# A change to a kernel

A Trainium2 kernel in raw Bass. Each change is traced through the code before it is run; then its result is given, and at the end why.

## The inputs

From the reference program:

~~~python
kernel_name = 'mk_recurrent_d4_jaxref_r8_7c1c13'
~~~

The reference program's inputs, by name, type and shape:

~~~text
L0_attn_x: float32 [16, 256, 128]
L0_attn_Wq: float32 [128, 128]
L0_attn_bq: float32 [128]
L0_attn_Wk: float32 [128, 128]
L0_attn_bk: float32 [128]
L0_attn_Wv: float32 [128, 128]
L0_attn_bv: float32 [128]
L0_attn_Wo: float32 [128, 128]
L0_attn_bo: float32 [128]
L0_attn_relpos_table: float32 [64, 128]
L0_attn_ln_gamma: float32 [128]
L0_attn_ln_beta: float32 [128]
L0_attn_Wrk: float32 [128, 128]
L0_attn_brk: float32 [128]
L0_attn_Wrq: float32 [128, 128]
L0_attn_brq: float32 [128]
L0_ffn_W_exp: float32 [128, 512]
L0_ffn_b_exp: float32 [512]
L0_ffn_up_weights: float32 [9, 256, 2, 2]
L0_ffn_up_bias: float32 [512]
L0_ffn_down_weights: float32 [9, 256, 2, 2]
L0_ffn_W_con: float32 [512, 128]
L0_ffn_b_con: float32 [128]
L0_ffn_down_bias: float32 [128]
L1_attn_W_q: float32 [128, 128]
L1_attn_W_k: float32 [128, 128]
L1_attn_W_v: float32 [128, 128]
L1_ffn_slot_init: float32 [64, 128]
L1_ffn_w1: float32 [256, 64]
L1_ffn_b1: float32 [64]
L1_ffn_w2: float32 [64, 64]
L1_ffn_b2: float32 [64]
L1_ffn_tau: float32 [1]
L1_ffn_Wih: float32 [384, 128]
L1_ffn_Whh: float32 [384, 128]
L1_ffn_bih: float32 [384]
L1_ffn_bhh: float32 [384]
L1_ffn_wq: float32 [128, 32]
L1_ffn_bq: float32 [32]
L1_ffn_wk: float32 [128, 32]
L1_ffn_bk: float32 [32]
L1_ffn_wv: float32 [128, 128]
L1_ffn_bv: float32 [128]
L1_ffn_ln_g: float32 [128]
L1_ffn_ln_b: float32 [128]
L1_ffn_wvp: float32 [128, 128]
L1_ffn_bvp: float32 [128]
L1_ffn_wo: float32 [128, 128]
L1_ffn_bo: float32 [128]
L2_attn_qkv: float32 [128, 3, 16, 64]
L2_attn_out_w: float32 [16, 64, 128]
L2_attn_rpe_bias: float32 [16, 256]
L2_ffn_wq: float32 [128, 128]
L2_ffn_wk: float32 [128, 128]
L2_ffn_wv: float32 [128, 128]
L2_ffn_wp: float32 [128, 128]
L2_ffn_wo: float32 [128, 128]
L2_ffn_ln1_g: float32 [128]
L2_ffn_ln1_b: float32 [128]
L2_ffn_ln2_g: float32 [128]
L2_ffn_ln2_b: float32 [128]
L2_ffn_sel_w: float32 [128, 32]
L2_ffn_keys: float32 [32, 128, 128]
L2_ffn_values: float32 [32, 128, 128]
L3_attn_ln_g: float32 [128]
L3_attn_ln_b: float32 [128]
L3_attn_f_in_w: float32 [512, 128]
L3_attn_f_conv_w: float32 [256, 4]
L3_attn_f_conv_b: float32 [256]
L3_attn_f_xproj_w: float32 [96, 256]
L3_attn_f_dt_w: float32 [256, 64]
L3_attn_f_dt_b: float32 [256]
L3_attn_f_Alog: float32 [256, 16]
L3_attn_f_D: float32 [256]
L3_attn_f_out_w: float32 [128, 256]
L3_attn_b_in_w: float32 [512, 128]
L3_attn_b_conv_w: float32 [256, 4]
L3_attn_b_conv_b: float32 [256]
L3_attn_b_xproj_w: float32 [96, 256]
L3_attn_b_dt_w: float32 [256, 64]
L3_attn_b_dt_b: float32 [256]
L3_attn_b_Alog: float32 [256, 16]
L3_attn_b_D: float32 [256]
L3_attn_b_out_w: float32 [128, 256]
L3_ffn_router_w: float32 [128, 16]
L3_ffn_router_b: float32 [16]
L3_ffn_w_gate: float32 [16, 128, 176]
L3_ffn_w_up: float32 [16, 128, 176]
L3_ffn_w_down: float32 [16, 176, 128]
L3_ffn_sw_gate: float32 [128, 176]
L3_ffn_sw_up: float32 [128, 176]
L3_ffn_sw_down: float32 [176, 128]
~~~

## The kernel

This version passes the check below. Parts that the changes do not touch are left out, as marked.

~~~python
from contextlib import ExitStack
import numpy as np
import concourse.bass as bass
from concourse import mybir
F32 = mybir.dt.float32
U32 = mybir.dt.uint32
BF16 = mybir.dt.bfloat16
ALU = mybir.AluOpType
ACT = mybir.ActivationFunctionType
AX_X = mybir.AxisListType.X
P = 128
T = 256
NB = 16
H = 16
BANK = 512
LN_EPS = 1e-5
# ... lines 17 to 25 left out
    def sb(self, name, shape, dt=F32):
        return self.ctx.enter_context(self.nc.sbuf_tensor(f"{self.name}_{name}", shape, dt))
    def banks(self, name, n=1):
        return self.ctx.enter_context(self.nc.psum_tensor(f"{self.name}_{name}_psum", [P, n, BANK], F32))
    def sems(self, names):
        got = [self.ctx.enter_context(self.nc.semaphore(f"{self.name}_{n}")) for n in names.split()]
        self.nums += [s.num for s in got]
        return got[0] if len(got) == 1 else got
# ... lines 34 to 73 left out
    W = BANK
    N = x.shape[1] // W
# ... lines 76 to 87 left out
                         + (" " + beside["sems"] if beside else ""))
# ... lines 89 to 269 left out
def l0_attention(nc, c, d, tables, x, x_home, xn, s_out, scratch):
    WIN, HD, NG = 64, 8, 4
    NK = 3 * P
# ... lines 273 to 277 left out
    with Scope(nc, "a0") as s:
# ... lines 279 to 285 left out
        A, B = s.sb("A", [P, NG, 4, NK]), s.sb("B", [P, NG, 4, 320])
# ... lines 287 to 380 left out
        pj = s.banks("project", 1)
# ... lines 382 to 407 left out
        with nc.Block() as block:
# ... lines 409 to 531 left out
            def _(act):
# ... lines 533 to 560 left out
                def exps(k, g):
# ... lines 562 to 566 left out
                    for t in range(2):
                        act.wait_ge(logits, 8 * k + 2 * g + t + 1)
                        nc.scalar.activation(pr[:, k % 2, g, tile[t]], lg[:, k % 2, g, tile[t]], ACT.Exp, scale=-1.0,
                                             bias=nmax[:, k % 2, g, t:t + 1],
# ... lines 571 to 761 left out
def l0_ffn(nc, c, tables, xn, g_out):
# ... lines 763 to 765 left out
    with Scope(nc, "f0m") as s:
# ... lines 767 to 769 left out
        W = BANK
# ... lines 771 to 776 left out
        with nc.Block() as block:
# ... lines 778 to 806 left out
            def _(act):
                act.wait_ge(kept, 1)
                for k in range(NCH):
                    if k >= 2:
                        act.wait_ge(y_mm, k - 1)
                    for f in range(NF):
                        act.wait_ge(up_mm, NF * k + f + 1)
                        nc.scalar.activation(hid[:, k % 2, f, :], hp[:, f, :], ACT.Gelu,
                                             bias=bias_up[:, f:f + 1]).then_inc(acted, 1)
# ... lines 816 to 828 left out
def l2_attention(nc, c, d, vec, loads, ahead, beside, x, xn, s_out, g):
# ... lines 830 to 833 left out
    NK = 3 * P
    NSEQ = xn.shape[1] // T
    with Scope(nc, "a2") as s:
        wqkv = s.sb("wqkv", [P, 3, H * HD])
        wo = s.sb("wo", [P, NP2, P])
        bias = s.sb("bias", [P, H, NK])
# ... lines 840 to 843 left out
        with Scope(nc, "a2t") as t:
# ... lines 845 to 867 left out
            gate_and_norm(nc, c, x, xn, s_out, g, gate=True, again=(g, vec[:, 0:1], vec[:, 1:2]), loads=loads, ahead=ahead,
                          beside={"sems": "rpe_in zeroed padded summed ready rows_out bias_in " + beside["sems"],
# ... lines 870 to 886 left out
        NS = NSEQ * ND
# ... lines 888 to 893 left out
        def beside(p):
# ... lines 895 to 906 left out
        with nc.Block() as block:
            @block.tensor
            def _(pe):
# ... lines 910 to 952 left out
                def weigh(p):
# ... lines 954 to 958 left out
                    for q in range(2):
                        for kt in range(2):
                            for i in range(2):
                                o = ob[HD * i:HD * i + HD, 0, q * T + kt * P:(q + 1) * T]
                                col = HD * (2 * (2 * r + q) + i)
                                ins = nc.tensor.matmul(o, v[:, b % 2, kt, col:col + HD],
                                                       pt[:, (4 * p + 2 * q + i) % NPT, turned[kt]], start=kt == 0, stop=kt == 1,
                                                       skip_group_check=True)
# ... lines 967 to 980 left out
            def _(act):
# ... lines 982 to 993 left out
                def exps(p, i):
# ... lines 995 to 997 left out
                    for t in range(2):
                        q = 2 * i + t
                        act.wait_ge(logits, 8 * p + q + 1)
                        nc.scalar.activation(pr[:, h % NPR, tile[t]], lg[:, h % NL, tile[t]], ACT.Exp, scale=-1.0,
                                             bias=nmax[:, p % NST, q:q + 1],
# ... lines 1003 to 1099 left out
def relative_attention(nc, c, tables, src, xa, out):
# ... lines 1101 to 1104 left out
    with Scope(nc, "r2") as s:
# ... lines 1106 to 1127 left out
        def beside(p):
# ... lines 1129 to 1131 left out
        with nc.Block() as block:
            @block.tensor
            def _(pe):
# ... lines 1135 to 1195 left out
                def add_position(k, i):
                    pe.wait_ge(g_ready, 2 * k + i + 1)
                    for t in range(2):
                        for half in range(2):
                            for a in range(2):
                                r = slice(64 * a, 64 * a + 64)
                                ins = mm(lb[:, 2 * i + a, t * T:(t + 1) * T], g_[r, k % NGB, i, half, t * P:(t + 1) * P],
                                         key_trig[r, half, :], start=False, stop=t == 1 and half == 1, tile_position=(64 * a, 0),
                                         skip_group_check=True)
# ... lines 1205 to 1215 left out
                def weigh(k):
# ... lines 1217 to 1222 left out
                    for kt in range(2):
                        for g in range(4):
                            ins = mm(ob[rows(g), 0, 0:T], v[:, b % 2, 4 * kt + g, 32 * j:32 * j + 32], pt[:, k % 2, g, kt, :],
                                     start=j == 0 and kt == 0, stop=j == 3 and kt == 1, tile_position=(0, 32 * g),
                                     skip_group_check=True)
# ... lines 1228 to 1257 left out
            def _(act):
                def keep(what, b):
                    if what == "qk":
# ... lines 1261 to 1263 left out
                        nc.scalar.activation(qs[:], zb[:, 0, 0:T], ACT.Copy, scale=float(HD) ** -0.5).then_inc(q_sb, 1)
                    elif what == "v":
# ... lines 1266 to 1268 left out
                        nc.scalar.activation(v[:, b % 2, :, :].rearrange("p a (j e) -> p a j e", e=40)[:, :, :, 0:HD],
                                             zb[:, 1, 0:T].rearrange("p (a j e) -> p a j e", a=8, j=NG),
                                             ACT.Copy).then_inc(v_sb, 1)
                def keep_o(b):
# ... lines 1273 to 1275 left out
                    nc.scalar.activation(o_raw[:], ob[:, 0, 0:T], ACT.Copy).then_inc(o_sb, 1)
                def exps(k, g):
# ... lines 1278 to 1283 left out
                    for t in range(2):
                        nc.scalar.activation(pr[:, k % 2, g, t, :], lb[:, g, t * T:(t + 1) * T], ACT.Exp,
                                             bias=nmax[:, k % 2, g, t:t + 1],
                                             accum_out=sums[:, b % 2, t, h:h + 1]).then_inc(probs, 1)
                def turn(k, g):
# ... lines 1289 to 1291 left out
                    nc.scalar.activation(pt[:, k % 2, g, :, :].rearrange("p k t -> p (k t)"), tb[:, 0, :],
                                         ACT.Copy).then_inc(pt_lo, 1)
# ... lines 1294 to 1399 left out
def relu_experts(nc, c, d, weights, src, x2, out):
    E, TOPK, W = 32, 4, BANK
    NCH, NT = x2.shape[1] // W, W // P
# ... lines 1403 to 1405 left out
    with Scope(nc, "m2") as s:
        gate_rows = nc.dram_tensor("m2_gate_rows", (E, x2.shape[1]), F32).ap()
        spread = s.sb("gate_spread", [P, NG, GE, W])
        sel, rest, gate = (s.sb(n, [P, 2, NT, E]) for n in ("scores", "not_chosen", "gate"))
# ... lines 1410 to 1416 left out
        (sel_mm, scored, topped, top_cut, replaced, marked, gated, gate_mm, gate_kept, rows_out, h_mm, h_gated, o_mm, added,
         *spread_in) = s.sems("sel_mm scored topped top_cut replaced marked gated gate_mm gate_kept rows_out h_mm h_gated o_mm "
# ... lines 1419 to 1421 left out
        with nc.Block() as block:
            @block.tensor
            def _(pe):
                mm = nc.tensor.matmul
                def score(k):
                    if k:
                        pe.wait_ge(scored, k)
                    for t in range(NT):
                        n = k * W + t * P
                        ins = mm(sc[:, 0, t * E:(t + 1) * E], x2[:, n:n + P], selw[:], start=True, stop=True,
                                 skip_group_check=True)
# ... lines 1433 to 1463 left out
            def _(act):
                for k in range(NCH):
# ... lines 1466 to 1473 left out
                    nc.scalar.activation(gate_t[:, k % 2, :], tb[:, 0, 0:P], ACT.Copy).then_inc(gate_kept, 1)
            @block.vector
            def _(dve):
                def choose(k):
# ... lines 1478 to 1489 left out
                    nc.vector.tensor_tensor(gate[:, h, :, :], rest[:, h, :, :], sel[:, h, :, :], ALU.not_equal).then_inc(marked, 1)
                    dve.wait_ge(marked, k + 1)
                    nc.vector.tensor_tensor(gate[:, h, :, :], gate[:, h, :, :], sel[:, h, :, :], ALU.mult).then_inc(gated, 1)
# ... lines 1493 to 1514 left out
            def _(sp):
                def put_rows(k):
                    sp.wait_ge(gate_kept, k + 1)
                    for t in range(NT):
                        n = k * W + t * P
                        sp.dma_start(gate_rows[:, n:n + P], gate_t[E * t:E * (t + 1), k % 2, :]).then_inc(rows_out, 16)
                def spread_gates(g):
# ... lines 1522 to 1526 left out
                    sp.dma_start(spread[:, g % NG, :, :], gate_rows[e:e + GE, cols(k)].unsqueeze(0).broadcast_to(
                        [P, GE, W])).then_inc(spread_in[g % NG], 16)
# ... lines 1529 to 1534 left out
def l3_attention(nc, c, d, router, route, x_res, xn, s_out, spare):
    DI, NS, DR, KC = 256, 16, 64, 4
    NK, TC, W2 = DI // P, T // P, 2 * T
    NPAIR, NLOW = NS // 2, DR + 2 * NS
# ... lines 1539 to 1552 stand in the diff
        E, TOPK, CAP, PER, NT = route.E, route.TOPK, route.CAP, route.PER, route.NT
        rw, rb = s.sb("router_w", [P, E]), s.sb("router_b", [P, E])
# ... lines 1555 to 1561 stand in the diff
                      (w["D"][:], column(d[x + "_D"])), (w["out"][:], d[x + "_out_wT"].rearrange("(c p) k -> p c k", p=P))]
        dA = s.sb("dA", [P, NDA, 2, NK, 2, T])
        def two(name, shape, dt=F32):
            return [s.sb(f"{name}{i}", shape, dt) for i in range(2)]
        dt, dtu = two("dt", [P, NK, W2]), two("dt_u", [P, NK, W2])
        zs = two("silu_z", [P, 2, TC * DI])
        dtuT = two("dt_u_turned", [P, 2, TC, DI])
# ... lines 1569 to 1579 left out
        keep, from_row, dest = s.sb("keep", [P, NT, TOPK]), s.sb("from_row", [P, NT, TOPK]), s.sb("dest", [P, NT, TOPK])
        zero = s.sb("zero", [P, P])
        nowhere_i, nowhere = s.sb("nowhere_i", [P, E, PER], mybir.dt.int32), s.sb("nowhere", [P, E, PER])
        def load_weights(sp, weights_in, *_):
# ... lines 1584 to 1594 stand in the diff
                nc.scalar.activation(w["A"][:], w["A"][:], ACT.Exp).then_inc(A_exp, 1)
        def negate_A(dve, weights_in, A_exp, log_mm):
            dve.wait_ge(A_exp, 2)
            for w in W:
                nc.vector.tensor_scalar(w["A"][:], w["A"][:], -1.0, None, ALU.mult)
            dve.wait_ge(log_mm, 1)
            nc.vector.tensor_tensor(probs, table(rt[:, 0, :]), rb[:].unsqueeze(1).broadcast_to([P, NT, E]), ALU.add)
        def router_logits(pe, k, weights_in, A_exp, log_mm):
            if k == 0:
                pe.wait_ge(weights_in, 16 * len(pairs))
            for n in range(4 * k, 4 * k + 4):
                ins = nc.tensor.matmul(rt[:, 0, n * E:(n + 1) * E], xn[:, n * P:(n + 1) * P], rw[:], start=True, stop=True,
                                       skip_group_check=True)
            if n == NT - 1:
                ins.then_inc(log_mm, 1)
# ... lines 1610 to 1613 left out
            nc.gpsimd.iota(ints[:, E:], pattern=[[P * TOPK, NT], [1, TOPK]], base=E * CAP, channel_multiplier=TOPK)
            for i in range(NDA):
                nc.gpsimd.memset(dA[:, i, :, :, :, 0:1], 0.0)
        with Scope(nc, "a3r") as r:
# ... lines 1618 to 1624 stand in the diff
        u, ud = s.sb("u", [P, NK, W2]), s.sb("u_D", [P, NK, W2])
        ex = s.sb("exp", [P, NK, W2])
        low = s.sb("dt_B_C", [DR + 2 * NS, W2])
        Bt = two("B_turned", [P, NPAIR, 2 * TC, 2])
        diag = s.sb("B_diag", [P, NDIAG, 2 * TC, 2, P])
        h = s.sb("h", [P, NH, 2, T])
        Cs = spare[:, 0:NCS * W2].rearrange("p (r n t) -> p r n t", r=NCS, n=2)
        yzd = s.sb("yz", [P, NK, W2])
        db = s.banks("dBu", 4)
        yT = s.banks("y", 2)
        pj = s.banks("pj", 2)
        NG4 = NT // 4
        FIRST_CLEAR = 8
        (cleared, tokens_lo, tokens_hi, turned_mm, lo_taken, hi_taken, step, exped, picked, count_mm, counted,
         indexed) = s.sems("cleared tokens_lo tokens_hi turned_mm lo_taken hi_taken step exped picked count_mm counted "
                           "indexed")
# ... lines 1641 to 1650 stand in the diff
            return a.rearrange("p (s t) -> p s t", s=2)
        LAST = UNITS * STEPS - 1
        with nc.Block() as block:
            @block.tensor
            def _(pe):
# ... lines 1656 to 1678 stand in the diff
                            to = (q * TC + tc) * P
                            ins = mm(pj[:, k, to:to + P], src, c["ident"][:], start=True, stop=True, is_transpose=True)
                    ins.then_inc(yzd_mm, 1)
                def low_proj(N):
                    if N >= 2:
                        pe.wait_ge(yzd_sb, 2 * (N - 2) + 1)
                    pe.wait_ge(u_act, 2 * N + 2)
                    for k in range(NK):
                        ins = mm(pj[0:DR + 2 * NS, 0, :], W[N % 2]["xp"][:, k, :], u[:, k, :], start=k == 0, stop=k == NK - 1)
# ... lines 1688 to 1696 left out
                def dt_proj(N, k):
# ... lines 1698 to 1701 left out
                    mm(pj[:, k, :], W[N % 2]["dt"][:, k * P:(k + 1) * P], low[0:DR, :], start=True, stop=True).then_inc(dt_mm, 1)
                def out_proj(V):
                    if V + 2 < UNITS:
                        pe.wait_ge(dt_raw, 4 * (V + 2) + 2)
                    pe.wait_ge(yzd_sb, 2 * V + 2)
                    for k in range(NK):
                        ins = mm(pj[:, 0, :], W[V % 2]["out"][:, k, :], yzd[:, k, :], start=k == 0, stop=k == NK - 1)
# ... lines 1709 to 1732 left out
                def drive(g, second):
                    U, j = g // STEPS, g % STEPS
# ... lines 1735 to 1737 left out
                    else:
                        if j == 0:
                            pe.wait_ge(dtuT_sb, 2 * U + 2)
# ... lines 1741 to 1743 left out
                    for tc in range(TC):
                        for half in range(2):
# ... lines 1746 to 1748 left out
                            ins = mm(dst[:, :, tc * P + HALF * half:tc * P + HALF * (half + 1)],
                                     dtuT[U % 2][rows, q, tc, k * P:(k + 1) * P], diag[rows, M % NDIAG, q * TC + tc, :, rows],
                                     start=True, stop=True, tile_position=(HALF * half, 0), skip_group_check=True)
                            if tc == TC - 1:
                                ins.then_inc(dbu_mm if second else half_mm, 1)
                def sum_states(g):
                    U, j = g // STEPS, g % STEPS
                    m, q = j // 2, j % 2
                    if m == 0:
                        if U:
                            pe.wait_ge(gated, 2 * (U - 1) + q + 1)
                        else:
                            pe.wait_ge(counted, 1)
                        pe.wait_ge(ud_sb, 2 * U + 2)
                        for tc in range(TC):
                            for k in range(NK):
                                mm(yT[:, q, tc * DI + k * P:tc * DI + (k + 1) * P],
                                   ud[:, k, q * T + tc * P:q * T + (tc + 1) * P], c["ident"][:], start=tc == k == 0,
                                   stop=False, is_transpose=True, skip_group_check=True)
                    for k in range(NK):
                        pe.wait_ge((hc_dve, hc_pool)[k], g + 1)
                        for n in range(2):
                            for tc in range(TC):
                                ins = mm(yT[:, q, tc * DI + k * P:tc * DI + (k + 1) * P],
                                         h[:, (NK * g + k) % NH, n, tc * P:(tc + 1) * P], c["ident"][:], start=False,
                                         stop=m == NPAIR - 1 and n == 1, is_transpose=True, skip_group_check=True)
# ... lines 1775 to 1784 left out
                    flat = both.rearrange("p t e -> p (t e)")
                    mm(yT[:, 0, :], c["earlier"][:], flat, start=True, stop=True)
                    mm(yT[:, 1, :], c["ones"][:], flat, start=True, stop=True).then_inc(count_mm, 1)
# ... lines 1788 to 1794 stand in the diff
                turn_b(0)
                dt_proj(0, 0)
                dt_proj(0, 1)
# ... lines 1798 to 1804 left out
                for g in range(LAST + 1):
                    U, j = g // STEPS, g % STEPS
                    N, V = U + 1, U - 1
                    drive(g, True)
# ... lines 1809 to 1819 stand in the diff
                        if j in (11, 12):
                            z_proj(N, j - 11)
# ... lines 1822 to 1827 stand in the diff
                        if j == 10:
                            out_proj(V)
                    if g >= LAG:
                        sum_states(g - LAG)
                for g in range(LAST + 1 - LAG, LAST + 1):
                    sum_states(g)
                turn_back(UNITS - 1, 0)
                turn_back(UNITS - 1, 1)
                out_proj(UNITS - 1)
            @block.scalar
            def _(act):
                ac = nc.scalar.activation
                def reverse(N):
# ... lines 1841 to 1851 stand in the diff
                        act.wait_ge(y_mm, (N - 1) * STEPS + 2)
                    ac(ud[:, k, :], u[:, k, :], ACT.Copy, scale=W[N % 2]["D"][:, k:k + 1]).then_inc(ud_sb, 1)
                def silu_z(U):
                    act.wait_ge(z_raw, 2 * U + 2)
                    ac(zs[U % 2][:], zs[U % 2][:], ACT.Silu).then_inc(z_sb, 1)
                def take_turned(V, k):
                    act.wait_ge(yzd_mm, 2 * V + k + 1)
                    if V:
                        act.wait_ge(out_mm, V)
                    src = by_seq(pj[:, k, :])
                    ac(by_seq(yzd[:, k, :]), src[:, :, ::-1] if V % 2 else src, ACT.Copy).then_inc(yzd_sb, 1)
                def take_low(N):
# ... lines 1864 to 1867 left out
                    ac(low[:], pj[0:DR + 2 * NS, 0, :], ACT.Copy).then_inc(low_sb, 1)
                def take_b(N):
                    act.wait_ge(b_mm, N + 1)
                    ac(Bt[N % 2][:].rearrange("p m q n -> p q m n"),
                       pj[:, 1, 0:2 * TC * NLOW].rearrange("p (q e) -> p q e", q=2 * TC)[:, :, DR:DR + NS].rearrange(
                           "p q (m n) -> p q m n", n=2), ACT.Copy).then_inc(b_sb, 1)
                def take_dt(N, k):
# ... lines 1875 to 1879 left out
                    bias = W[N % 2]["dtb"][:, k:k + 1]
                    ac(ex[:, k, :], pj[:, k, :], ACT.Abs, bias=bias).then_inc(dt_raw, 1)
                    ac(dt[N % 2][:, k, :], pj[:, k, :], ACT.Relu, bias=bias).then_inc(dt_raw, 1)
                def log_dt(N):
                    act.wait_ge(dt_raw, 4 * N + 4)
                    ac(ex[:], ex[:], ACT.Exp, scale=-1.0).then_inc(dt_exp, 1)
                    act.wait_ge(dt_exp, N + 1)
                    ac(ex[:], ex[:], ACT.Ln, bias=c["ones"][:, 0:1]).then_inc(dt_log, 1)
                def take_dtu(N, q):
                    act.wait_ge(dtuT_mm, 2 * N + q + 1)
                    ac(dtuT[N % 2][:, q, :, :].rearrange("p c e -> p (c e)"), pj[:, q, :], ACT.Copy).then_inc(dtuT_sb, 1)
                def take_z(N, q):
# ... lines 1892 to 1894 left out
                    ac(zs[N % 2][:, q, :], pj[:, 1 - q, :], ACT.Copy).then_inc(z_raw, 1)
                def decay(M, k):
                    U, m = M // NPAIR, M % NPAIR
                    if m == 0:
                        act.wait_ge(dt_sb, 2 * U + k + 1)
                    if M >= NDA:
                        act.wait_ge(scanned, 4 * (M - NDA + 1))
                    for n in range(2):
                        ins = ac(dA[:, M % NDA, :, k, n, 1:], by_seq(dt[U % 2][:, k, :])[:, :, 1:], ACT.Exp,
                                 scale=W[U % 2]["A"][:, k, 2 * m + n:2 * m + n + 1])
                    ins.then_inc(dA_sb, 1)
                def take_tokens(m):
                    act.wait_ge(turned_mm, m + 1)
                    ac(h[:, m, :, :].rearrange("p n t -> p (n t)"), db[:, m, :], ACT.Copy).then_inc(lo_taken, 1)
                take_tokens(0)
                take_tokens(1)
                act.wait_ge(step, 2)
# ... lines 1912 to 1917 stand in the diff
                take_b(0)
                take_dt(0, 0)
                take_dt(0, 1)
                log_dt(0)
                reverse(1)
# ... lines 1923 to 1928 left out
                times_D(0, 0)
                times_D(0, 1)
# ... lines 1931 to 1933 left out
                for g in range(LAST + 1):
                    U, j = g // STEPS, g % STEPS
                    N, V = U + 1, U - 1
                    if N < UNITS and j == 13:
                        take_dtu(N, 0)
# ... lines 1939 to 1964 stand in the diff
                take_turned(UNITS - 1, 1)
            @block.sync
            def _(sp):
                def store(N):
                    sp.wait_ge(low_sb, N + 1)
                    sp.dma_start(scratch[N % 2].rearrange("q n t -> n q t"), by_seq(low[DR + NS:, :])).then_inc(bc_st, 16)
                    sp.wait_ge(bc_st, 16 * (N + 1))
                def read_c(g):
                    U, m, q = g // STEPS, g % STEPS // 2, g % 2
                    if g >= NCS:
                        sp.wait_ge(hc_dve, g - NCS + 1)
                        sp.wait_ge(hc_pool, g - NCS + 1)
                    rows = scratch[U % 2, q:q + 1, 2 * m:2 * m + 2, :]
                    sp.dma_start(Cs[:, g % NCS, :, :], rows.broadcast_to([P, 2, T])).then_inc(c_rd[g % NCS], 16)
# ... lines 1979 to 1983 left out
                def clear(e):
                    rows = route.slots(route.x_rows, e)
                    sp.dma_start(rows[:, :, 0:P], zero[:].unsqueeze(1).broadcast_to([P, PER, P])).then_inc(cleared, 16)
# ... lines 1987 to 1989 left out
                    sp.dma_start(rows, zero[:].unsqueeze(1).broadcast_to([P, n, P])).then_inc(cleared, 16)
                put_tokens(0)
                store(0)
                for g in range(LAST + 1):
                    U, j = g // STEPS, g % STEPS
# ... lines 1995 to 1999 left out
                    if j == 12 and U + 1 < UNITS:
                        store(U + 1)
                sp.wait_ge(cleared, 16 * 3 * E)
            @block.gpsimd
            def _(pool):
                tt = nc.gpsimd.tensor_tensor
                def spread_diagonal(M):
                    U, m = M // NPAIR, M % NPAIR
                    pool.wait_ge(b_sb, U + 1)
                    if M >= NDIAG:
                        pool.wait_ge(dbu_mm, 4 * (M - NDIAG + 1))
                    src = Bt[U % 2][:, m, :, :].rearrange("p q (n o) -> p (q n) o", o=1)
                    nc.gpsimd.affine_select(out=diag[:, M % NDIAG, :, :, :].rearrange("p q n t -> p (q n) t"),
                                            in_=src.broadcast_to([P, 4 * TC, P]), compare_op=ALU.is_equal, fill=0.0, base=0,
                                            pattern=[[0, 4 * TC], [-1, P]], channel_multiplier=1).then_inc(diag_sb, 1)
                def times_c(g):
                    pool.wait_ge(c_rd[g % NCS], 16 * (g // NCS + 1))
# ... lines 2017 to 2022 stand in the diff
                def times_u(N, k):
                    pool.wait_ge(dt_sb, 2 * N + k + 1)
                    if N == 1 and k == 0:
                        pool.wait_ge(indexed, 1)
                    if N >= 2:
# ... lines 2028 to 2033 stand in the diff
                spread_diagonal(0)
                spread_diagonal(1)
# ... lines 2036 to 2051 stand in the diff
                reduce = nc.vector.tensor_reduce
                link = Link(dve, step)
                def per_tile(v):
                    return v.unsqueeze(2).broadcast_to([P, NT, E])
                def per_expert(v):
                    return v.unsqueeze(1).broadcast_to([P, NT, E])
# ... lines 2058 to 2080 left out
                def place():
                    gate = route.gate
# ... lines 2083 to 2085 left out
                    for k in range(TOPK):
                        link(tt(gate[:, :, k], best[:, k, :], inv[:], ALU.mult))
# ... lines 2088 to 2105 left out
                    link(tt(gate[:], gate[:], keep[:], ALU.mult))
# ... lines 2107 to 2123 left out
                def times_c(g):
                    dve.wait_ge(c_rd[g % NCS], 16 * (g // NCS + 1))
                    dve.wait_ge(scanned, NK * g + 1)
                    r = NK * g % NH
                    tt(h[:, r, :, :], h[:, r, :, :], Cs[:, g % NCS, :, :], ALU.mult).then_inc(hc_dve, 1)
                def gate(V, q):
                    dve.wait_ge(y_mm, V * STEPS + STEPS - 1 + q)
                    dve.wait_ge(z_sb, V + 1)
                    tt(zs[V % 2][:, q, :], yT[:, q, :], zs[V % 2][:, q, :], ALU.mult).then_inc(gated, 1)
                def finish_out(V):
                    dve.wait_ge(out_mm, V + 1)
                    if V % 2:
                        dve.wait_ge(summed, V)
                    tt(s_out[:, cols(V)], (xn, s_out)[V % 2][:, cols(V)], pj[:, 0, :], ALU.add).then_inc(summed, 1)
                pick()
                for m in range(4, NG4):
                    take_tokens(m)
                place()
# ... lines 2142 to 2155 stand in the diff
        s.barrier()
class Route:
    def __init__(self, nc, s, tokens):
        self.E, self.TOPK = 16, 2
# ... lines 2160 to 2162 left out
        self.gate, self.dest_u = s.sb("gate", [P, self.NT, self.TOPK]), s.sb("dest", [P, self.NT, self.TOPK], U32)
# ... lines 2164 to 2173 left out
def l3_ffn(nc, c, d, route, xn, g_out):
    E, TOPK, PER, NT = route.E, route.TOPK, route.PER, route.NT
# ... lines 2176 to 2179 left out
    with Scope(nc, "f3") as s:
# ... lines 2181 to 2190 left out
        tr, gp, upp, op = s.banks("turned", 2), s.banks("gate", 2), s.banks("up", 2), s.banks("o", 2)
        (turn_mm, turn_sb, g_mm, u_mm, silued, hidden, o_mm, o_sb, weighed, combined, back_mm, added, id_made, id_sb, goal_sb, x_in,
         shared_in, loaded) = s.sems(
            "turn_mm turn_sb g_mm u_mm silued hidden o_mm o_sb weighed combined back_mm added id_made id_sb goal_sb x_in "
            "shared_in loaded")
        rows_in = [s.sems(f"rows_in{m}") for m in range(QUADS)]
        y_in = [s.sems(f"y_in{m}") for m in range(QUADS)]
        sent = [s.sems(f"sent{i}") for i in range(NSENT)]
        y_out = [s.sems(f"y_out{i}") for i in range(NX)]
# ... lines 2200 to 2204 left out
        with nc.Block() as block:
# ... lines 2206 to 2275 left out
            def _(act):
                def turn(i):
                    n, q = chunks[i][2], i - NSH
                    act.wait_ge(turn_mm, q + 1)
                    if q >= NXT:
                        act.wait_ge(u_mm, i - NXT + 1)
                    nc.scalar.activation(xeT[:, q % NXT, 0:n * P], tr[:, q % 2, 0:n * P], ACT.Copy).then_inc(turn_sb, 1)
                for i in range(NCH):
# ... lines 2284 to 2291 left out
                    nc.scalar.activation(sg[:, i % NH, :, 0:w], gp[0:FH, i % 2, 0:2 * w].rearrange("p (a t) -> p a t", a=2),
                                         ACT.Silu).then_inc(silued, 1)
                for n in range(NT):
# ... lines 2295 to 2298 left out
                    nc.scalar.activation(acc[:, n % NG, :], two[:, n, 0, 0:P], ACT.Copy,
                                         scale=route.gate[:, n, 0:1]).then_inc(weighed, 1)
# ... lines 2301 to 2322 left out
            def _(dve):
                tt, stt = nc.vector.tensor_tensor, nc.vector.scalar_tensor_tensor
                def hide(i):
                    w = chunks[i][2] * P
                    dve.wait_ge(silued, i + 1)
                    dve.wait_ge(u_mm, i + 1)
# ... lines 2329 to 2413 left out
def l1_layer(nc, c, da, d, x, xn, s_out, g_out):
    SL, DQ = 64, 32
    W2 = 2 * T
# ... lines 2417 to 2420 left out
    with Scope(nc, "l1") as s:
        W = s.sb("W_kqv", [P, 3, P])
# ... lines 2423 to 2458 left out
        gate_and_norm(nc, c, x, xn, s_out, g_out, gate=True, ahead=loads,
                      beside={"sems": "ones_set zeros_set selected", "pool": constants})
        m8 = s.sb("top8", [P, 2, 4, 8])
        ex, rep, sel, am = (s.sb(n, [P, 2, 4, SL]) for n in ("exps", "replaced", "chosen", "alpha_raw"))
# ... lines 2463 to 2476 left out
        LB, A, B = (4, 5), (2, 3), (6, 7)
# ... lines 2478 to 2532 left out
        with nc.Block() as block:
            @block.tensor
            def _(pe):
# ... lines 2536 to 2571 left out
                def gather_slots(p):
                    pe.wait_ge(alphaed, p + 1)
                    pe.wait_ge(xt_sb, p + 1)
                    for t in range(2):
                        for i in range(2):
                            ins = mm(ps[SL * i:SL * (i + 1), B[p // PH], p % PH * P:(p % PH + 1) * P], al[:, p % 3, 2 * t + i, :],
                                     xt[:, p, 2 * i + t, :], start=t == 0, stop=t == 1, tile_position=(0, SL * i),
                                     skip_group_check=True)
# ... lines 2580 to 2761 left out
            def _(act):
# ... lines 2763 to 2791 left out
                def take_qk(H):
                    act.wait_ge(q_mm, H + 1)
                    ac(qS[H][0:DQ, :], ps[0:DQ, A[H], :], ACT.Identity, bias=bqk[:, 0:1],
                       scale=float(DQ) ** -0.5).then_inc(q_sb, 1)
# ... lines 2796 to 2830 left out
                def finish_g(H, grp):
                    act.wait_ge(out_mm, 2 * (2 * H + grp + 1))
                    act.wait_ge(feat_mm, 1)
                    ac(out_pairs(g_out, H, grp, 0), ps[:, OUT[H][grp][0], :].rearrange("p (r n) -> p r n", r=2), ACT.Identity,
                       bias=vec[:, 4:5]).then_inc(g_act, 1)
                def finish_s(p):
                    act.wait_ge(qb_mm, p + 1)
                    act.wait_ge(feat_sb, 1)
                    for i in range(2):
                        n = 2 * p + i
                        ac(s_out[:, n * T:(n + 1) * T], ps[:, p % 2, i * T:(i + 1) * T], ACT.Copy,
                           scale=feat[:, n:n + 1]).then_inc(s_act, 1)
# ... lines 2843 to 2938 left out
            def _(dve):
# ... lines 2940 to 2976 left out
                def scale(H):
# ... lines 2978 to 3122 left out
            {"sems": "filled lower selected", "pool": constants, "vector_last": head_mask})
def third_layer(nc, c, da, d, x, xn, s, g):
    E = 32
    with Scope(nc, "f2") as f:
        vec = f.sb("vectors", [P, 4])
        tables, ahead, beside = relative_tables(f, d)
# ... lines 3129 to 3151 left out
        gate_and_norm(nc, c, x, xn, s, g, gate=True, norm=False, out=out)
# ... lines 3153 to 3169 left out
~~~

## The check

Each version is built for the chip and then run in the instruction-level simulator with its race detector on. The run must end, and the outputs must be finite and agree with the reference within bounds. A version can fail by a data race, a semaphore race, a deadlock, NaN or inf, wrong values, a read of memory that it has not written, or a refusal by the build. The simulator fills memory that was never written with NaN and refuses most reads of bytes that still belong to an earlier tile.

## Change 1, to the kernel above

~~~diff
--- before.py
+++ after.py
@@ -1539,14 +1539,14 @@
     STEPS = 2 * NPAIR
     UNITS = xn.shape[1] // W2 * 2
     NH, NDA, NDIAG, NCS, AHEAD = 8, 4, 3, 6, 3
-    LAG = 2
+    LAG = 3
     DIRS = ("f", "b")
     HALF = P // 2
     normed = s_out
     with Scope(nc, "a3") as s:
         vec = s.sb("vectors", [P, 2])
         scratch = nc.dram_tensor("a3_b_c_rows", (2, 2, NS, T), F32).ap()
-        W = [{"in": s.sb(f"{x}_in", [P, 2 * DI]), "conv": s.sb(f"{x}_conv", [P, KC, DI]), "cb": s.sb(f"{x}_cb", [P, NK]),
+        W = [{"in": s.sb(f"{x}_in", [P, 2 * DI]), "conv": s.sb(f"{x}_conv", [P, NK, KC]), "cb": s.sb(f"{x}_cb", [P, NK]),
               "xp": s.sb(f"{x}_xproj", [P, NK, DR + 2 * NS]), "dt": s.sb(f"{x}_dt", [DR, DI]),
               "dtb": s.sb(f"{x}_dtb", [P, NK]), "A": s.sb(f"{x}_A", [P, NK, NS]), "D": s.sb(f"{x}_D", [P, NK]),
               "out": s.sb(f"{x}_out", [P, NK, P])} for x in DIRS]
@@ -1555,7 +1555,7 @@
         pairs = [(rw[:], router["router_w"]),
                  (rb[:], router["router_b"].rearrange("(a n) -> a n", a=1).broadcast_to([P, E]))]
         for x, w in zip(DIRS, W):
-            pairs += [(w["in"][:], d[x + "_in_wT"]), (w["conv"][:], d[x + "_conv_wT"].rearrange("(o k) e -> o k e", o=1).broadcast_to([P, KC, DI])),
+            pairs += [(w["in"][:], d[x + "_in_wT"]), (w["conv"][:], d[x + "_conv_wT"].rearrange("k (c p) -> p c k", p=P)),
                       (w["cb"][:], column(d[x + "_conv_b"])),
                       (w["xp"][:], d[x + "_xproj_wT"].rearrange("(c p) k -> p c k", p=P)), (w["dt"][:], d[x + "_dt_wT"]),
                       (w["dtb"][:], column(d[x + "_dt_b"])), (w["A"][:], d[x + "_Alog"].rearrange("(c p) k -> p c k", p=P)),
@@ -1584,11 +1584,6 @@
             for dst, src in pairs:
                 sp.dma_start(dst, src, allow_slow_non_contiguous=True).then_inc(weights_in, 16)
             sp.wait_ge(weights_in, 16 * len(pairs))
-        def fold_conv(dve, weights_in, *_):
-            dve.wait_ge(weights_in, 16 * len(pairs))
-            for w in W:
-                for i in range(KC):
-                    nc.vector.tensor_tensor(w["conv"][:, i, :], w["conv"][:, i, :], w["in"][:, 0:DI], ALU.mult)
         def exp_A(act, weights_in, A_exp, *_):
             act.wait_ge(weights_in, 16 * len(pairs))
             for w in W:
@@ -1618,7 +1613,7 @@
             rt = r.banks("router", 2)
             gate_and_norm(nc, c, x_res, xn, s_out, spare, gate=True, again=(normed, vec[:, 0:1], vec[:, 1:2]),
                           loads=[(vec[:, i:i + 1], column(d[v])) for i, v in enumerate(("ln_g", "ln_b"))],
-                          beside={"sems": "weights_in A_exp log_mm", "sync": load_weights, "vector_between": fold_conv,
+                          beside={"sems": "weights_in A_exp log_mm", "sync": load_weights,
                                   "scalar": exp_A, "vector_last": negate_A, "pool": constants, "var": rt,
                                   "tensor": router_logits})
         tx = s.sb("x_reversed", [P, W2])
@@ -1641,10 +1636,10 @@
         c_rd = [s.sems(f"c_rd{i}") for i in range(NCS)]
         (u_mm, z_mm, low_mm, b_mm, dt_mm, dtuT_mm, half_mm, dbu_mm, y_mm, yzd_mm, out_mm, tx_sb, u_act, z_raw, z_sb, low_sb, b_sb,
          dt_raw, dt_exp, dt_log, dtuT_sb, yzd_sb, dA_sb, bc_st, scanned, hc_dve, gated, summed, diag_sb, dt_sb, dtu_sb,
-         hc_pool, ud_sb) = s.sems(
+         hc_pool, ud_sb, u_raw, conv_sb) = s.sems(
             "u_mm z_mm low_mm b_mm dt_mm dtuT_mm half_mm dbu_mm y_mm yzd_mm out_mm tx_sb u_act z_raw z_sb low_sb b_sb "
             "dt_raw dt_exp dt_log dtuT_sb yzd_sb dA_sb bc_st scanned hc_dve gated summed diag_sb dt_sb dtu_sb "
-            "hc_pool ud_sb")
+            "hc_pool ud_sb u_raw conv_sb")
         def cols(U):
             return slice(U // 2 * W2, (U // 2 + 1) * W2)
         def by_seq(a):
@@ -1656,23 +1651,17 @@
                 mm = nc.tensor.matmul
                 def source(N):
                     return (normed[:, cols(N)], tx[:])[N % 2]
-                def u_proj(N, k, taps):
-                    if taps[0] == KC - 1:
-                        if N:
-                            pe.wait_ge(dtuT_sb, 2 * (N - 1) + k + 1)
-                        if k == 0 and N % 2:
-                            pe.wait_ge(tx_sb, N // 2 + 1)
-                    for i in taps:
-                        sh = KC - 1 - i
-                        ins = mm(by_seq(pj[:, k, :])[:, :, sh:], W[N % 2]["conv"][:, i, k * P:(k + 1) * P],
-                                 by_seq(source(N))[:, :, 0:T - sh], start=sh == 0, stop=i == 0, skip_group_check=True)
-                    if taps[-1] == 0:
-                        ins.then_inc(u_mm, 1)
+                def u_in(N, k):
+                    if N:
+                        pe.wait_ge(dtuT_sb, 2 * (N - 1) + k + 1)
+                    if k == 0 and N % 2:
+                        pe.wait_ge(tx_sb, N // 2 + 1)
+                    mm(pj[:, k, :], W[N % 2]["in"][:, k * P:(k + 1) * P], source(N), start=True, stop=True).then_inc(u_mm, 1)
                 def turn_back(V, k):
                     if k == 0:
                         pe.wait_ge(gated, 2 * V + 2)
                         if V + 2 < UNITS:
-                            pe.wait_ge(u_act, 2 * (V + 2) + 2)
+                            pe.wait_ge(u_raw, 4 * (V + 2) + 4)
                     for q in range(2):
                         for tc in range(TC):
                             src = zs[V % 2][:, q, tc * DI + k * P:tc * DI + (k + 1) * P]
@@ -1788,7 +1777,7 @@
                 for m in range(4):
                     turn_tokens(m)
                 for k in range(NK):
-                    u_proj(0, k, (3, 2, 1, 0))
+                    u_in(0, k)
                 for m in range(4, NG4):
                     turn_tokens(m)
                 low_proj(0)
@@ -1809,11 +1798,12 @@
                     if g < LAST:
                         drive(g + 1, False)
                     if N < UNITS:
-                        if j in (0, 1, 2, 3):
-                            u_proj(N, j // 2, ((3, 2), (1, 0))[j % 2])
-                        if j == 6:
+                        if g == 0:
+                            u_in(N, 0)
+                            u_in(N, 1)
+                        if j == 7:
                             low_proj(N)
-                        if j == 7:
+                        if j == 8:
                             turn_b(N)
                         if j in (8, 9):
                             dt_proj(N, j - 8)
@@ -1822,6 +1812,9 @@
                         if j == 13:
                             turn_dtu(N, 0)
                             turn_dtu(N, 1)
+                    if U + 2 < UNITS and j == 14:
+                        u_in(U + 2, 0)
+                        u_in(U + 2, 1)
                     if V >= 0:
                         if j in (5, 6):
                             turn_back(V, j - 5)
@@ -1841,11 +1834,17 @@
                     if N >= 3:
                         act.wait_ge(z_mm, 2 * (N - 2) + 2)
                     ac(by_seq(tx[:]), by_seq(normed[:, cols(N)])[:, :, ::-1], ACT.Copy).then_inc(tx_sb, 1)
-                def silu_u(N, k):
+                def take_u(N, k):
                     act.wait_ge(u_mm, 2 * N + k + 1)
                     if N:
+                        act.wait_ge(dt_sb, 2 * N)
                         act.wait_ge(dtu_sb, 2 * N)
-                    ac(u[:, k, :], pj[:, k, :], ACT.Silu, bias=W[N % 2]["cb"][:, k:k + 1]).then_inc(u_act, 1)
+                        act.wait_ge(ud_sb, 2 * N)
+                    ac(ex[:, k, :], pj[:, k, :], ACT.Copy).then_inc(u_raw, 1)
+                    ac(u[:, k, :], pj[:, k, :], ACT.Copy, scale=W[N % 2]["conv"][:, k, KC - 1:KC]).then_inc(u_raw, 1)
+                def silu_u(N, k):
+                    act.wait_ge(conv_sb, (KC - 1) * (2 * N + k + 1))
+                    ac(u[:, k, :], u[:, k, :], ACT.Silu, bias=W[N % 2]["cb"][:, k:k + 1]).then_inc(u_act, 1)
                 def times_D(N, k):
                     act.wait_ge(u_act, 2 * N + k + 1)
                     if N:
@@ -1912,6 +1911,8 @@
                 ac(probs, probs, ACT.Exp).then_inc(exped, 1)
                 take_tokens(2)
                 take_tokens(3)
+                take_u(0, 0)
+                take_u(0, 1)
                 silu_u(0, 0)
                 silu_u(0, 1)
                 take_low(0)
@@ -1939,26 +1940,32 @@
                         take_dtu(N, 1)
                     if g // 2 + AHEAD < UNITS * NPAIR:
                         decay(g // 2 + AHEAD, j % 2)
-                    if j == 4:
+                    if j == 5:
                         silu_z(U)
                     if N < UNITS:
-                        if j == 4:
+                        if g == 0:
+                            take_u(N, 0)
+                            take_u(N, 1)
+                        if j == 5:
                             silu_u(N, 0)
                             silu_u(N, 1)
-                        if j == 6:
+                        if j == 7:
                             take_low(N)
-                        if j == 7:
+                        if j == 8:
                             take_b(N)
-                        if j in (14, 15):
-                            times_D(N, j - 14)
+                        if j == 10:
+                            times_D(N, 0)
+                            times_D(N, 1)
                         if j in (8, 9):
                             take_dt(N, j - 8)
                         if j == 9:
                             log_dt(N)
                         if j in (11, 12):
                             take_z(N, j - 11)
-                        if j == 15 and U % 2 and U + 2 < UNITS:
-                            reverse(U + 2)
+                    if U % 2 and j == 2 and U + 2 < UNITS:
+                        reverse(U + 2)
+                    if U + 2 < UNITS and j in (14, 15):
+                        take_u(U + 2, j - 14)
                     if V >= 0 and j in (5, 6):
                         take_turned(V, j - 5)
                 take_turned(UNITS - 1, 0)
@@ -2017,6 +2024,15 @@
                     pool.wait_ge(scanned, NK * g + 2)
                     r = (NK * g + 1) % NH
                     tt(h[:, r, :, :], h[:, r, :, :], Cs[:, g % NCS, :, :], ALU.mult).then_inc(hc_pool, 1)
+                def conv(N, k, sh):
+                    if sh == 1:
+                        pool.wait_ge(u_raw, 4 * N + 2 * k + 2)
+                    else:
+                        pool.wait_ge(conv_sb, (KC - 1) * (2 * N + k) + sh - 1)
+                    to = by_seq(u[:, k, :])[:, :, sh:]
+                    nc.gpsimd.scalar_tensor_tensor(out=to, in0=by_seq(ex[:, k, :])[:, :, 0:T - sh],
+                                                   scalar=W[N % 2]["conv"][:, k, KC - 1 - sh:KC - sh], in1=to, op0=ALU.mult,
+                                                   op1=ALU.add).then_inc(conv_sb, 1)
                 def add_log(N, k):
                     pool.wait_ge(dt_log, N + 1)
                     tt(dt[N % 2][:, k, :], dt[N % 2][:, k, :], ex[:, k, :], ALU.add).then_inc(dt_sb, 1)
@@ -2028,6 +2044,9 @@
                         pool.wait_ge(dtuT_mm, 2 * (N - 2) + 2)
                     tt(dtu[N % 2][:, k, :], dt[N % 2][:, k, :], u[:, k, :], ALU.mult).then_inc(dtu_sb, 1)
                 for k in range(NK):
+                    for sh in range(1, KC):
+                        conv(0, k, sh)
+                for k in range(NK):
                     add_log(0, k)
                 for k in range(NK):
                     times_u(0, k)
@@ -2036,16 +2055,21 @@
                 for g in range(LAST + 1):
                     U, j = g // STEPS, g % STEPS
                     M = g // 2 + 2
+                    times_c(g)
                     if j % 2 == 0 and M < UNITS * NPAIR:
                         spread_diagonal(M)
-                    times_c(g)
                     if U + 1 < UNITS:
+                        if g == 0:
+                            conv(1, 0, 1)
+                        if j < 5:
+                            conv(U + 1, (j + 1) // (KC - 1), (j + 1) % (KC - 1) + 1)
                         if j == 9:
                             add_log(U + 1, 0)
                             add_log(U + 1, 1)
-                        if j == 10:
-                            times_u(U + 1, 0)
-                            times_u(U + 1, 1)
+                        if j in (10, 11):
+                            times_u(U + 1, j - 10)
+                    if U + 2 < UNITS and j == 15:
+                        conv(U + 2, 0, 1)
             @block.vector
             def _(dve):
                 tt, ts, stt = nc.vector.tensor_tensor, nc.vector.tensor_scalar, nc.vector.scalar_tensor_tensor
@@ -2142,14 +2166,13 @@
                 for g in range(LAST + 1):
                     U, j = g // STEPS, g % STEPS
                     V = U - 1
+                    if V >= 0 and j in (2, 3):
+                        gate(V, j - 2)
                     scan(g, 0)
                     scan(g, 1)
                     times_c(g)
-                    if V >= 0:
-                        if j in (1, 2):
-                            gate(V, j - 1)
-                        if j == 10:
-                            finish_out(V)
+                    if V >= 0 and j == 11:
+                        finish_out(V)
                 gate(UNITS - 1, 0)
                 gate(UNITS - 1, 1)
                 finish_out(UNITS - 1)
~~~

### Trace

1. Hunks in order.
   - `LAG` goes from 2 to 3.
   - `conv` becomes `[P, NK, KC]`, with a new DMA view.
   - `fold_conv` and its `vector_between` entry go.
   - Semaphores `u_raw` and `conv_sb` are added.
   - PE: `u_in` replaces `u_proj` (pj banks), `turn_back` waits on `u_raw`, `low_proj` moves to j=7 and `turn_b` to j=8.
   - ACT: `take_u` writes `ex` and `u`, `silu_u` works in place, and `silu_z`, `times_D` and `reverse` move.
   - Pool: `conv` is added, `times_c` precedes `spread_diagonal`, and `times_u` is split.
   - DVE: `gate` moves to j=2,3 before the scans, and `finish_out` to j=11.

2. Weights. The source view `"k (c p) -> p c k"` gives [128, 2, 4], matching `conv`. Its last step is DI elements, so descriptors are per element, and the call carries `allow_slow_non_contiguous=True`. The source has three non-mergeable dims. Whether the builder accepts that is not printed, so it stays a small risk. Tables shrink from 4096 to 32 bytes per partition and direction. `len(pairs)` is unchanged. Other `gate_and_norm` calls pass no `vector_between`, so the key is optional. The dropped DVE wait on `weights_in` also covered `rb`. `negate_A` waits `A_exp` 2, raised by ACT after its own full `weights_in` wait, and that orders it.

3. Arithmetic. Tap i was shifted by sh = 3-i. Now sh=0 is `scale=conv[..., 3]` in `take_u`, and `conv(N,k,sh)` uses column 3-sh: 2, 1, 0. `ex[0:T-sh]` feeds `u[sh:]`, per sequence through `by_seq`. Bias and Silu follow. The result is the same function, since scaling the projection's output channel equals scaling its weight column.

4. Operands. `scalar_tensor_tensor` on GpSimd reads `ex`, `u` and a [P,1] fp32 scalar, all SBUF, with no PSUM. The Trainium skill forbids PSUM to this engine and lists no rule against this operation. The ACT reads of pj are fp32. `u_in` writes 512 fp32 columns, one bank.

5. Counts. `take_u(N,k)` raises `u_raw` to 4N+2k+2, and `conv` sh=1 waits exactly that. `conv` sh=2,3 wait 3(2N+k)+1 and +2, so each in-place add waits for the previous one. For (1,0) these are 6, 7, 8, and `silu_u(1,0)` waits 9. For N=1, the Pool runs (0,1) at g=0, then j=0..4 give (0,2), (0,3), (1,1), (1,2), (1,3). For N=2, (0,1) comes at U=0, j=15, and the rest at U=1. For the last N, both guards hold at U=N-2 and U=N-1. All six adds run once, in order.

6. Does `take_u(N)` overwrite live data at unit N-2, j=14? For N=2 it waits `dt_sb` 4 (both `add_log(1)`, readers of `ex`), `dtu_sb` 4 (`times_u(1)`, reader of `u`) and `ud_sb` 4 (`times_D(1)`). The PE reader `low_proj(1)` is finished, since ACT drained `low` in `take_low(1)` at j=7. The later `take_dt(2)` writes `ex` at unit 1, j=8, after `silu_u(2)` waited for the last conv. Closed for both buffers. N=1 at g=0 waits 2, 2, 2, all supplied before the loop.

7. pj banks. `u_in(2,k)` at U=0, j=14 waits `dtuT_sb` 3 or 4, from `take_dtu(1,k)`, the last reader of each bank. `turn_back(V)` at U=V+1 waits `u_raw` 4(V+2)+4, so `take_u(U+1)` has read both banks. For V=0 that is 12, reached at U=0, j=15. With V+2=UNITS no such projection exists, and `drive` at j=0 waited `dtuT_sb`. `low_proj(N)` waits `u_act` 2N+2, which follows both takes, and `yzd_sb` for bank 0. `turn_b` waits on left-out lines, but it now has the same one-step spacing after `low_proj`. The last `turn_back(UNITS-1)` follows the `gated` count raised behind `finish_out(UNITS-2)` on the DVE.

8. `tx`. `reverse(3)` at U=1, j=2 waits `z_mm` 4, that is `z_proj(1)`, issued at U=0, j=11,12. `u_in(1)` read `tx` earlier on the same PE queue, and matmuls complete in program order. `u_in(3)` at U=1, j=14 waits `tx_sb` 2, the second reverse. The source columns of `normed` for unit 3 are block 1. `finish_out(0)` writes block 0, so they do not meet. An even unit reads `normed` before its own block is overwritten a unit later.

9. `ud`. `times_D(N)` moves to j=10 and overwrites the single buffer. It waits `y_mm` 16(N-1)+2, which covers the only two reads (q=0 and q=1). With LAG 3 the PE issues those at j=3 and j=4, so the wait is met before j=10.

10. Does LAG 3 deadlock with `NH` = 8? Slots hold four steps. Reuse by scan g needs `sum_states(g-4)`, issued in PE iteration g-1. That iteration's `drive(g, False)` needs the db banks of scan g-2, already complete. At U=1, j=4, scan 20 needs `sum_states(16)`, which waits `gated` 1, from DVE j=2. At j=5, `sum_states(17)` waits `gated` 2, from j=3. The exact wait in `scan` is left out, and even one step stricter would not close a cycle. The tail loop drains the final three steps.

11. `gate(0,0)` at DVE g=18 waits `y_mm` 15, that is `sum_states(14)` in PE iteration 17, which needs scans up to 16 and `times_c(14)`. `gate(0,1)` at g=19 waits 16, PE iteration 18. Both precede scan g and need nothing from it. `silu_z(0)` ran at j=5 of unit 0.

12. Pool order. `times_c(g)` first waits for scan g. `spread_diagonal(g//2+2)` is wanted only from `drive(g+4)`, so no loop forms. ACT `silu_u` at j=5 needs Pool iteration 4, which needs scans to j=4, and their dA was made three pairs ahead. `turn_dtu` at j=13 follows `times_u` at j=10,11. `times_u(N)` needs `dt_sb` from j=9.

13. `finish_out(V)` at j=11 waits `out_mm` from PE iteration 10. `z_proj(N,1)` at iteration 12 takes bank 0, and its guard is left out. Scan 11 of the DVE needs no PE iteration 12, so a `summed` wait there would be met.

14. Prologue. `u_in(0)` → `take_u(0)` → six Pool adds → `silu_u(0)` → `low_proj(0)`. The Pool adds come before `add_log(0)`, matching the chain.

15. Forecast. The riskiest new access is ACT's early overwrite of `ex` and `u` at j=14, closed by the `dt_sb`, `dtu_sb` and `ud_sb` waits. What remains open is acceptance of the three-dim weight DMA and of the GpSimd operation by the builder. No printed line makes either fail, so a pass is expected.

Verdict before the run: it passes the check (chance of passing: 82 in 100).

### Result

The version was refused by the build.

~~~text
ValueError: Unable to balance aps with more than 3 dims for APs a3_31964_f_conv and L3_attn_f_conv_wT with shapes [128, 8, 1, 1] and [128, 2, 4, 1]; aps [[8, 128], [1, 8], [1, 1], [1, 1]] and [[1, 128], [128, 2], [256, 4], [1, 1]]
  line 206, in gate_and_norm: @block.sync
  line 213, in _: also("sync", sp)
  line 93, in also: beside[place](engine, *own)
  line 1585, in load_weights: sp.dma_start(dst, src, allow_slow_non_contiguous=True).then_inc(weights_in, 16)
~~~

## Why change 1 failed

Another version passed the same check. Against the failing version (the hunks that bear on the fault; 4 others are left out):

~~~diff
--- before.py
+++ after.py
@@ -1555,7 +1555,7 @@
         pairs = [(rw[:], router["router_w"]),
                  (rb[:], router["router_b"].rearrange("(a n) -> a n", a=1).broadcast_to([P, E]))]
         for x, w in zip(DIRS, W):
-            pairs += [(w["in"][:], d[x + "_in_wT"]), (w["conv"][:], d[x + "_conv_wT"].rearrange("k (c p) -> p c k", p=P)),
+            pairs += [(w["in"][:], d[x + "_in_wT"]), *((w["conv"][:, k, :], d[x + "_conv_wT"][:, k * P:(k + 1) * P].rearrange("k p -> p k")) for k in range(NK)),
                       (w["cb"][:], column(d[x + "_conv_b"])),
                       (w["xp"][:], d[x + "_xproj_wT"].rearrange("(c p) k -> p c k", p=P)), (w["dt"][:], d[x + "_dt_wT"]),
                       (w["dtb"][:], column(d[x + "_dt_b"])), (w["A"][:], d[x + "_Alog"].rearrange("(c p) k -> p c k", p=P)),
~~~

The failing line is the source view `d[x + "_conv_wT"].rearrange("k (c p) -> p c k", p=P)`, paired with `w["conv"][:]`. With p innermost in DRAM, its three dims are [1, 128], [128, 2], [256, 4] as [step, count]. The pair 128×2 and 256×4 cannot merge in the order c, k: stepping c twice by 128 reaches 256, but k is the inner dim with the larger step.

The last step is 256, not 1, and the message prints a fourth dim `[1, 1]`. The destination tile is contiguous, so its c and k have collapsed to `[1, 8]`. Matching 8 against 2 × 4 on top of the unit dim takes four dims, and the message states the limit: "Unable to balance aps with more than 3 dims". That rule comes from the message. `allow_slow_non_contiguous=True` on `sp.dma_start` does not lift it. The neighbour `"(c p) k -> p c k"` has a contiguous k, so it needs no added dim.

The repair's `pairs` line issues one DMA per k, with source dims [1, 128] and [256, 4]. A trailing unit dim makes three. The same eight values per partition arrive, so it cures the cause. The waits use `16 * len(pairs)` and follow the longer list. The message is raised at the `sp.dma_start` in `load_weights`, so the hunks left out do not bear on it.

On a chip. The build refuses this version, so no program exists and nothing reaches a chip.

The trace in hindsight. Step 2 went wrong. It found "three non-mergeable dims" and "descriptors are per element", then filed the matter as "a small risk", and step 15 forecast a pass on "No printed line makes either fail". It set `allow_slow_non_contiguous=True` beside the per-element descriptors and never counted the dim that a non-unit last step adds. The printed comparison was at hand: the accepted `"(c p) k -> p c k"` views already use three dims and end in a contiguous one, whereas the new view uses three and ends in step 256.

Step 4 rested `nc.gpsimd.scalar_tensor_tensor` on the absence of a rule, and step 15 rightly kept its acceptance open. Whether the build would take that instruction is not shown, since the refusal came at `load_weights`.

The semaphore counts of step 5, such as waits of 6, 7, 8 and then 9 for unit 1, recount correctly, but no run tested them in this version.

To carry over. When a DMA view is rearranged so that its last step is no longer 1, write out the [step, count] list of both sides, add the trailing `[1, 1]`, and count against this builder's limit of three dims; the flag for slow non-contiguous transfers did not raise that limit here.
